# A change to a kernel

A Trainium2 kernel in raw Bass. Each change is traced through the code before it is run; then its result is given, and at the end why.

## The inputs

From the reference program:

~~~python
kernel_name = 'mk_hybrid_d2_jaxref_r8_ac4a48'
~~~

The reference program's inputs, by name, type and shape:

~~~text
L0_attn_a_x: float32 [1, 2048, 128]
L0_attn_a_Wk: float32 [128, 128]
L0_attn_a_Wq: float32 [128, 128]
L0_attn_a_Wv: float32 [128, 128]
L0_attn_a_Wu: float32 [128, 128]
L0_attn_a_bu: float32 [128]
L0_attn_b_norm_g: float32 [128]
L0_attn_b_norm_b: float32 [128]
L0_attn_b_in_proj_w: float32 [512, 128]
L0_attn_b_conv_w: float32 [256, 4]
L0_attn_b_conv_b: float32 [256]
L0_attn_b_x_proj_w: float32 [40, 256]
L0_attn_b_dt_proj_w: float32 [256, 8]
L0_attn_b_dt_proj_b: float32 [256]
L0_attn_b_log_A: float32 [256, 16]
L0_attn_b_Dp: float32 [256]
L0_attn_b_out_proj_w: float32 [128, 256]
L0_ffn_w12: float32 [8, 512, 128]
L0_ffn_w3: float32 [8, 128, 256]
L0_ffn_gate_w: float32 [8, 128]
L1_attn_a_Wq: float32 [128, 128]
L1_attn_a_Wk: float32 [128, 128]
L1_attn_a_Wv: float32 [128, 128]
L1_attn_a_Wo: float32 [128, 128]
L1_attn_a_bo: float32 [128]
L1_attn_b_W_in: float32 [384, 128]
L1_attn_b_W_out: float32 [128, 128]
L1_attn_b_W_g1: float32 [128, 128]
L1_attn_b_W_g2: float32 [128, 128]
L1_attn_b_ln_w: float32 [128]
L1_ffn_gate_w: float32 [16, 128]
L1_ffn_e_bias: float32 [16]
L1_ffn_gate_proj: float32 [16, 64, 128]
L1_ffn_up_proj: float32 [16, 64, 128]
L1_ffn_down_proj: float32 [16, 128, 64]
L1_ffn_shared_gate_w: float32 [64, 128]
L1_ffn_shared_up_w: float32 [64, 128]
L1_ffn_shared_down_w: float32 [128, 64]
~~~

## The kernel

This version passes the check below. Parts that the changes do not touch are left out, as marked.

~~~python
from contextlib import ExitStack
import numpy as np
import concourse.bass as bass
from concourse import mybir
ALU = mybir.AluOpType
ACT = mybir.ActivationFunctionType
F32 = mybir.dt.float32
BF16 = mybir.dt.bfloat16
F32R = mybir.dt.float32r
U32 = mybir.dt.uint32
AX_X = mybir.AxisListType.X
P = 128
T = 2048
NT = T // P
CH = 512
NC_ = T // CH
TPC = CH // P
# ... lines 18 to 34 left out
    def after(self, eng, ins):
        self.mark(ins)
        self.wait(eng)
# ... lines 38 to 47 left out
    def sb(self, name, shape, dt=F32):
# ... lines 49 to 55 left out
class LayerNorm:
    def __init__(self, core, ctx, name, src, out, outT, gain=None, shift=None, banks=(0, 1), high=None):
        nc = core.nc
        self.core, self.src, self.out, self.outT = core, src, out, outT
# ... lines 60 to 78 left out
        nc, line = self.core.nc, self.core.dve_line
# ... lines 80 to 109 left out
    def copy_turned(self, act, chunks):
        nc = self.core.nc
        for c in chunks:
# ... lines 113 to 119 left out
            elif self.shift is None:
                nc.scalar.activation(dst, bank, ACT.Identity, scale=self.gain).then_inc(self.T_ready, 1)
            else:
                nc.scalar.activation(dst, bank, ACT.Identity, bias=self.shift, scale=self.gain).then_inc(self.T_ready, 1)
    def tensor(self, pe, then=lambda c: None):
        nc, core = self.core.nc, self.core
# ... lines 126 to 138 left out
        self.core = core
# ... lines 140 to 165 left out
        self.core, self.src, self.out, self.outT = core, src, out, outT
        self.bank, self.high, self.low = bank, high, low
# ... lines 168 to 182 left out
        nc, line = self.core.nc, self.core.dve_line
# ... lines 184 to 206 left out
        nc, core = self.core.nc, self.core
# ... lines 208 to 215 left out
        bank, cols = self.core.ps[:, self.bank, :], slice(c * CH, (c + 1) * CH)
# ... lines 217 to 223 left out
def softmax_attention(core):
# ... lines 225 to 239 left out
    with ExitStack() as ctx:
        def sb(name, shape, dt=F32):
            return ctx.enter_context(nc.sbuf_tensor(name, shape, dt))
        xn, xnT = core.xn, core.xnT
        ln = LayerNorm(core, ctx, "ln_a", core.x, xn, xnT)
# ... lines 245 to 250 left out
        mx = sb("row_max", [P, NT, 2])
# ... lines 252 to 256 left out
        o_sb = sb("o_sb", [P, CH])
        whole = [probs[:, i, :] for i in range(2)]
        parts = sb("parts", [P, 2, NPART, T], BF16)
        attT, den = sb("attT", [P, T]), xnT
# ... lines 261 to 303 left out
        def _(sp):
# ... lines 305 to 334 left out
            def store_o(head):
                sp.wait_ge(evacuated, head + 1)
                for c in range(NC_):
                    sp.dma_start(od[:, head, :, c * CH:(c + 1) * CH],
                                 o_sb[32 * c:32 * c + VROWS, :]).then_inc(o_stored, 16)
# ... lines 340 to 359 left out
            for which, dst in enumerate((attT, den)):
# ... lines 361 to 368 left out
            sp.dma_start(attT[FULL:P, :].rearrange("s (k n) -> s k n", n=P), late[:, 0, :]).then_inc(late_placed, 16)
        @block.gpsimd
        def _(pool):
# ... lines 372 to 404 left out
            for a in (attT, den):
# ... lines 406 to 418 left out
        def _(pe):
# ... lines 420 to 475 left out
                    pe.wait_ge(exp_done, j * (4 * BODY) + 4 * (m + 1))
                    for c in range(NC_):
                        last = nc.tensor.matmul(core.ps[32 * c:32 * c + VROWS, O_BANK, :], v_head[buf][:, kt, :],
                                                probs[:, m % RING, c * CH:(c + 1) * CH],
                                                start=kt == 0, stop=kt == NT - 1)
                    last.then_inc(pv_done, 1)
            for gs in range(BODY):
                if gs == LAG_S:
                    pe.wait_ge(ones_placed, 16 * NBUF)
                slot(0, gs, True, gs >= LAG_S, gs >= LAG_V)
            with pe.Fori(1, LOOPED) as j:
                for gs in range(BODY):
                    slot(j, gs)
            for gs in range(NT + LAG_V):
                slot(LOOPED, gs, gs < NT, gs < NT + LAG_S)
            core.loaded(pe, "Wu0")
            pe.wait_ge(att_ready, NC_)
            pe.wait_ge(late_placed, 16)
            for g in range(NC_):
                for k in range(TPC):
                    last = nc.tensor.matmul(core.ps[:, g, k * P:(k + 1) * P], tile_of(attT, g * TPC + k), w["Wu0"][:],
                                            start=True, stop=True)
                last.then_inc(out_done, 1)
        @block.scalar
        def _(act):
            ln.scalar(act)
            for which, scale in enumerate((SCALE, 1.0)):
                for c in range(NC_):
                    act.wait_ge(proj, which * NC_ + c + 1)
                    cols = slice(c * CH, (c + 1) * CH)
                    nc.scalar.mul(whole[which][:, cols], core.ps[:, 4 + c, :], scale).then_inc(proj_used, 1)
                    act.wait_ge(proj_used, which * NC_ + c + 1)
                    nc.scalar.copy(parts[:, which, 0, cols], whole[which][:, cols]).then_inc(first_parts, 1)
            for g in range(NC_):
                act.wait_ge(proj, 2 * NC_ + g + 1)
                nc.scalar.copy(v_all[:, g * TPC:(g + 1) * TPC, :],
                               core.ps[:, 4 + g, :].rearrange("p (k d) -> p k d", d=P)).then_inc(proj_used, 1)
            def unit(j, us, first=False):
                if not first:
                    act.wait_ge(pv_done, j * BODY + (us - (RING - 1)))
                for c in range(NC_):
                    n = us * NC_ + c
                    act.wait_ge(s_done, j * (4 * BODY) + (n + 1))
                    nc.scalar.activation(probs[:, us % RING, c * CH:(c + 1) * CH], core.ps[:, S_BANK + n % S_RING, :],
                                         ACT.Exp).then_inc(exp_done, 1)
            def evacuate(head):
                act.wait_ge(pv_done, head * NT + NT)
                if not isinstance(head, int) or head:
                    act.wait_ge(o_stored, head * O_STORE)
                nc.scalar.copy(o_sb[:], core.ps[:, O_BANK, :]).then_inc(evacuated, 1)
            act.wait_ge(core.o_zeroed, 1)
            def body(j, units, first=False):
                for us in range(units):
                    if us % NT == 2 and not (first and us == 2):
                        evacuate(j * NBUF + (us // NT - 1))
                    unit(j, us, first and us < RING)
            body(0, BODY, first=True)
            with act.Fori(1, LOOPED) as j:
                body(j, BODY)
            body(LOOPED, NT)
            evacuate(HEADS - 1)
        @block.vector
        def _(dve):
            line = core.dve_line
            nc.vector.memset(core.ps[:, O_BANK, :], 0.0).then_inc(core.o_zeroed, 1)
            line.after(dve, nc.vector.memset(neg_max[:], 0.0))
            ln.vector(dve)
            for which in range(2):
                base = 3 * NC_ * which
                for step in range(3):
                    for c in range(NC_):
                        cols = slice(c * CH, (c + 1) * CH)
                        rest, (p0, p1, p2) = whole[which][:, cols], (parts[:, which, p, cols] for p in range(NPART))
                        if step == 0:
                            dve.wait_ge(first_parts, which * NC_ + c + 1)
                            ins = nc.vector.tensor_tensor(rest, rest, p0, ALU.subtract)
                        else:
                            dve.wait_ge(split_done, base + (step - 1) * NC_ + c + 1)
                            if step == 1:
                                ins = nc.vector.tensor_copy(p1, rest)
                            else:
                                ins = nc.vector.tensor_tensor(p2, rest, p1, ALU.subtract)
                        ins.then_inc(split_done, 1)
            def maxima(head, first_unit):
                for u in range(NT):
                    for b in range(2):
                        dve.wait_ge(p1_done, first_unit * 2 + (2 * u + b + 1))
                        nc.vector.tensor_reduce(mx[:, u, b:b + 1], core.ps[:, 2 * b:2 * b + 2, :],
                                                mybir.AxisListType.XY, ALU.max).then_inc(max_done, 1)
                dve.wait_ge(max_done, head * (2 * NT) + 2 * NT)
                nc.vector.tensor_reduce(neg_max[:, 0:NT], mx[:], AX_X, ALU.max, negate=True).then_inc(nm_found, 1)
                dve.wait_ge(nm_found, head + 1)
                if not isinstance(head, int) or head:
                    dve.wait_ge(nm_ready, head)
                nc.vector.transpose(nmT[:], neg_max[:]).then_inc(nm_turned, 1)
                dve.wait_ge(nm_turned, head + 1)
            maxima(0, 0)
            with dve.Fori(1, HEADS) as i:
                maxima(i, i * NT)
            for c in range(NC_):
                cols = slice(c * CH, (c + 1) * CH)
                if c == 0:
                    dve.wait_ge(cleared, 2)
                    dve.wait_ge(fin_loaded, 32)
                nc.vector.reciprocal(den[:, cols], den[:, cols]).then_inc(rden_ready, 1)
                dve.wait_ge(rden_ready, c + 1)
                nc.vector.tensor_tensor(attT[:, cols], attT[:, cols], den[:, cols], ALU.mult).then_inc(att_ready, 1)
            dve.wait_ge(late_loaded, 32)
            nc.vector.reciprocal(late[:, 1, :], late[:, 1, :]).then_inc(late_rden, 1)
            dve.wait_ge(late_rden, 1)
            nc.vector.tensor_tensor(late[:, 0, :], late[:, 0, :], late[:, 1, :], ALU.mult).then_inc(late_ready, 1)
            dve.wait_ge(bias_added, NT)
            for g in range(NC_):
                dve.wait_ge(out_done, g + 1)
                xs = core.x[:, g * TPC:(g + 1) * TPC, :]
                line.mark(nc.vector.tensor_tensor(xs, xs, core.ps[:, g, :].rearrange("p (k d) -> p k d", d=P), ALU.add))
            line.wait(dve)
def pick_top(core, dve, scores, top8, keep, work, k):
    nc, line = core.nc, core.dve_line
    ne = scores.shape[-1]
    kth = top8[:, :, k - 1:k].to_broadcast([P, NT, ne])
    line.mark(nc.vector.tensor_tensor(work["gt"][:], scores, kth, ALU.is_gt))
    line.after(dve, nc.vector.tensor_tensor(work["eq"][:], scores, kth, ALU.is_equal))
    line.mark(nc.vector.tensor_tensor_scan(out=work["nth"][:].rearrange("p t e -> p (t e)"),
                                           data0=keep[:].rearrange("p t e -> p (t e)"),
                                           data1=work["eq"][:].rearrange("p t e -> p (t e)"),
                                           initial=0.0, op0=ALU.mult, op1=ALU.add))
    line.after(dve, nc.vector.tensor_reduce(work["above"][:], work["gt"][:], AX_X, ALU.add))
    line.after(dve, nc.vector.tensor_scalar(work["room"][:], work["above"][:], -1.0, float(k), ALU.mult, ALU.add))
    line.after(dve, nc.vector.tensor_tensor(work["nth"][:], work["nth"][:],
                                            work["room"][:].unsqueeze(2).to_broadcast([P, NT, ne]), ALU.is_le))
    line.after(dve, nc.vector.tensor_tensor(work["nth"][:], work["nth"][:], work["eq"][:], ALU.mult))
    line.after(dve, nc.vector.tensor_tensor(work["sel"][:], work["gt"][:], work["nth"][:], ALU.add))
def experts_top2(core, tag):
    nc, w = core.nc, core.w
    NH = H0 // P
    UNITS = E0 * NH
    UP, DOWN = 0, 4
    with ExitStack() as ctx:
        def sb(name, shape, dt=F32):
            return ctx.enter_context(nc.sbuf_tensor(f"{tag}_{name}", shape, dt))
        cut = SplitRows(core, ctx, tag, E0, 2 * H0)
        ln = LayerNorm(core, ctx, f"ln_{tag}", core.x, core.xn, core.xnT, banks=(4, 5), high=cut.x_high)
        xnT = core.xnT
        AHEAD = 4
        scores = sb("scores", [P, NT, E0])
        top8 = sb("top8", [P, NT, 8])
        keep = sb("keep", [P, NT, E0])
        work = {n: sb(n, [P, NT, E0]) for n in ("gt", "eq", "nth", "sel")}
        work.update({n: sb(n, [P, NT]) for n in ("above", "room")})
        expd = sb("expd", [P, NT, E0])
        probs = sb("probs", [P, NT, E0])
        total = sb("total", [P, NT])
        gate = [sb(f"gate{i}", [P, CH]) for i in range(2)]
        hidden = [sb(f"hidden{i}", [P, NH, CH]) for i in range(2)]
        scored = core.sem(f"{tag}_scored")
        exp_in = core.sem(f"{tag}_exp_in")
        exp_out = core.sem(f"{tag}_exp_out")
        up_done = core.sem(f"{tag}_up")
        gate_done = core.sem(f"{tag}_gate")
        hidden_done = core.sem(f"{tag}_hidden")
        down_done = core.sem(f"{tag}_down")
        added = core.sem(f"{tag}_added")
        block = ctx.enter_context(nc.Block())
        @block.tensor
        def _(pe):
            core.loaded(pe, "gate0", "w12", "w3")
            def up(j, u, chunk):
                e, half = u // NH, u % NH
                if isinstance(j, int) and half == 0:
                    pe.wait_ge(cut.w_cut, e + 1)
                if not (isinstance(j, int) and u < 2):
                    pe.wait_ge(hidden_done, j * UNITS + (u - 1))
                for k in range(2):
                    col = (k * NH + half) * P
                    cut.matmul(core.ps[:, UP + 2 * (u % 2) + k, :], e, slice(col, col + P), chunk).then_inc(up_done, 1)
            def down(j, e):
                pe.wait_ge(hidden_done, j * UNITS + (e + 1) * NH)
                if not (isinstance(j, int) and e < 2):
                    pe.wait_ge(added, j * (E0 * TPC) + (e - 1) * TPC)
                for k in range(TPC):
                    for half in range(NH):
                        last = nc.tensor.matmul(core.ps[:, DOWN + e % 2, k * P:(k + 1) * P],
                                                hidden[e % 2][:, half, k * P:(k + 1) * P], w["w3"][:, e, half, :],
                                                start=half == 0, stop=half == NH - 1)
                last.then_inc(down_done, 1)
            def body(j, chunk):
                for e in range(E0):
                    for half in range(NH):
                        if e or not isinstance(j, int):
                            up(j, e * NH + half, chunk)
                    if e:
                        down(j, e - 1)
                down(j, E0 - 1)
            def start(c):
                pe.wait_ge(ln.T_ready, c + 1)
                for t in range(c * TPC, (c + 1) * TPC):
                    last = nc.tensor.matmul(core.ps[:, 7, t * E0:(t + 1) * E0], tile_of(xnT, t), w["gate0"][:],
                                            start=True, stop=True)
                if c == 0:
# ... lines 676 to 768 left out
def selective_scan(core):
    nc, w = core.nc, core.w
    PAD = DCONV - 1
    with ExitStack() as ctx:
        def sb(name, shape, dt=F32):
# ... lines 774 to 777 left out
        ln1 = LayerNorm(core, ctx, "ln_s1", core.x, core.xn, None)
        ln2 = LayerNorm(core, ctx, "ln_s2", core.xn, xn2, xnT, w["norm_g"][:], w["norm_b"][:])
# ... lines 780 to 856 left out
        def _(pool):
# ... lines 858 to 861 left out
            for t in range(NT):
                nc.gpsimd.tensor_tensor(core.x[:, t, :], core.x[:, t, :], core.xn[:, t, :], ALU.add).then_inc(residual, 1)
# ... lines 864 to 964 left out
        def _(act):
# ... lines 966 to 1004 left out
            for n, part in enumerate(parts):
                act.wait_ge(absolute, n + 1)
                nc.scalar.activation(part, part, ACT.Exp, scale=-1.0).then_inc(exp_done, 1)
# ... lines 1008 to 1015 left out
            def body(j):
                act.wait_ge(chunk_ready, j * 2 * ND + 2 * ND)
                for s in range(DS):
                    for d in range(ND):
# ... lines 1020 to 1022 left out
                        nc.scalar.activation(da(u), delta_c[d][:], ACT.Exp,
                                             scale=a_neg[:, d, s:s + 1]).then_inc(da_done, 1)
# ... lines 1025 to 1123 left out
def linear_attention(core):
    nc, w = core.nc, core.w
    SCALE = float(HD) ** -0.5 / P
    with ExitStack() as ctx:
        def sb(name, shape, dt=F32):
            return ctx.enter_context(nc.sbuf_tensor(f"l_{name}", shape, dt))
        ln = LayerNorm(core, ctx, "ln_l", core.x, core.xn, core.xnT)
# ... lines 1131 to 1216 left out
        def _(act):
            ln.scalar(act)
            act.wait_ge(kmax_done, 1)
            nc.scalar.activation(keT[:], core.ps[:, 2:6, :].rearrange("p b n -> p (b n)"), ACT.Exp, bias=k_max[:],
                                 accum_out=k_sum[:]).then_inc(k_exp, 1)
# ... lines 1222 to 1271 left out
def experts_top4(core, tag):
# ... lines 1273 to 1279 left out
    with ExitStack() as ctx:
        def sb(name, shape, dt=F32):
# ... lines 1282 to 1284 left out
        ln = ChunkNorm(core, ctx, f"ln_{tag}", core.x, core.xn, xnT, SCRATCH, cut.x_high, cut.x_low)
# ... lines 1286 to 1415 left out
        def _(act):
            def tanh(c):
                act.wait_ge(scored, c + 1)
                bank = SCRATCH if c else DOWN
                nc.scalar.activation(scores[:, c * TPC:(c + 1) * TPC, :],
                                     core.ps[:, bank, 0:TPC * E1].rearrange("p (t e) -> p t e", e=E1),
                                     ACT.Tanh, scale=0.5).then_inc(tanh_done, 1)
# ... lines 1423 to 1592 left out
def gated_linear_attention(core):
    nc, w = core.nc, core.w
    with ExitStack() as ctx:
        def sb(name, shape, dt=F32):
            return ctx.enter_context(nc.sbuf_tensor(f"g_{name}", shape, dt))
        ln = LayerNorm(core, ctx, "ln_g", core.x, core.xn, core.xnT)
# ... lines 1599 to 1612 left out
        o_gated, o_normed, o_T = core.xn, k_tok, kd[0]
# ... lines 1614 to 1726 left out
        def _(act):
# ... lines 1728 to 1730 left out
            for name in ("lg", "q", "g1", "v", "gate"):
                for c in range(NC_):
# ... lines 1733 to 1736 left out
                    if name == "lg":
                        ins = nc.scalar.activation(fT[:, cols], src, ACT.Tanh, scale=0.5)
# ... lines 1739 to 1742 left out
                    elif name == "gate":
                        ins = nc.scalar.activation(gate[:, c * TPC:(c + 1) * TPC, :], by_tile, ACT.Tanh, scale=0.5)
# ... lines 1745 to 1875 left out
    earlier = np.tril(np.ones((GROUPS, GROUPS), np.float32), -1)
    return {"pick": pick, "masks": np.stack(masks, 1).astype(np.int32),
            "earlier": np.broadcast_to(earlier.reshape(1, -1), (P, GROUPS * GROUPS))}
def stack(nc, x, out, weights, ident, stages):
    with ExitStack() as ctx:
        core = Core(nc, ctx)
        core.ps = ctx.enter_context(nc.psum_tensor("ps", [P, 8, CH], F32))
        core.x = core.sb("x_res", [P, NT, P])
        core.xn = core.sb("xn", [P, NT, P])
        core.xnT = core.sb("xnT", [P, T])
        core.ident = core.sb("ident", [P, P])
        core.one = core.sb("one", [P, 1])
        core.o_zeroed = core.sem("o_zeroed")
# ... lines 1889 to 1899 left out
        core.loaded = loaded
        core.load_weights = load_weights
# ... lines 1902 to 1910 left out
        core.stage_sems = []
# ... lines 1912 to 1932 left out
        return nc.dram_tensor(name, a.shape, mybir.dt.from_np(a.dtype), kind="ExternalInput").ap()
# ... lines 1934 to 1944 left out
~~~

## The check

Each version is built for the chip and then run in the instruction-level simulator with its race detector on. The run must end, and the outputs must be finite and agree with the reference within bounds. A version can fail by a data race, a semaphore race, a deadlock, NaN or inf, wrong values, a read of memory that it has not written, or a refusal by the build. The simulator fills memory that was never written with NaN and refuses most reads of bytes that still belong to an earlier tile.

## Change 1, to the kernel above

~~~diff
--- before.py
+++ after.py
@@ -556,6 +556,8 @@
                             else:
                                 ins = nc.vector.tensor_tensor(p2, rest, p1, ALU.subtract)
                         ins.then_inc(split_done, 1)
+            line.after(dve, nc.vector.tensor_tensor_reduce(out=o_sb[:], in0=core.ps[:, 0, :], in1=xn[:, 0:TPC, :].rearrange("p k d -> p (k d)"), scale=1.0, scalar=-3.0e38,
+                                           op0=ALU.add, op1=ALU.max, accum_out=mx[:, 0, 0:1]))
             def maxima(head, first_unit):
                 for u in range(NT):
                     for b in range(2):
~~~

### Trace

1. The diff has one hunk, in the attention stage's `block.vector` body, between the `split_done` loops and `def maxima`. It adds one `tensor_tensor_reduce`. Inputs are `core.ps[:, 0, :]` (PSUM bank 0, [128, 512] F32) and `xn[:, 0:TPC, :]` flattened to 4*128 = 512. Outputs are `o_sb[:]` ([128, 512]) and `mx[:, 0, 0:1]`. Its only semaphore is the one behind `line.after`, the Vector engine's own line.

2. Are the operands legal? VectorE may take one tensor input from PSUM; here the other is in SBUF. Shapes match at 512 columns, every visible dtype is F32, and both outputs are in SBUF. `xn[:, 0:4, :]` is contiguous along the free dimension, so the flattening holds. No space is added. Nothing printed gives a refusal.

3. Were the inputs written? `ln = LayerNorm(core, ctx, "ln_a", core.x, xn, xnT)` takes the default `banks=(0, 1)`, so its transposes fill banks 0 and 1 and `ln.vector(dve)` comes earlier in this stream. Before the new line the stream passed `first_parts` up to 1*4+3+1 = 8, which follows all q and k projections, and those use `xnT` through `proj`. The normalised rows therefore exist. ScalarE's reading of the turned chunks also precedes, since the projections consume them; its later v copies use banks 4 to 7. No ScalarE access to bank 0 is visible beside the new read.

4. Does the write of `mx[:, 0, 0:1]` collide with the first `tensor_reduce` into `mx[:, u, b:b + 1]` at u=0, b=0? `line.after` marks the instruction and makes the Vector queue wait for its completion. The reduce then overwrites the value, and `neg_max` never sees the added one.

5. Does the write of `o_sb` meet ScalarE's `nc.scalar.copy(o_sb[:], core.ps[:, O_BANK, :])`? The first `evacuate(0)` waits for `pv_done` >= 16. PV needs `exp_done`, and the score pass it follows uses the head's maxima, which this same queue produces after the new instruction has completed. The middle links lie in omitted lines, but the data flow supports the order, and the copy rewrites the tile. `store_o` waits for `evacuated`, so it sends the later contents.

6. Who writes bank 0 next? `maxima(0, 0)` at u=0, b=0 waits for `p1_done` >= 1, then reads `core.ps[:, 0:2, :]`. At b=1 it waits for 2 and reads banks 2 and 3; at u=15, b=1 it waits for 32. So the maxima pass on TensorE fills banks 0 and 1 before its first increment, once q and k parts are available.

7. Does anything hold that first TensorE write until the new read is over? The last signal before the addition is `ins.then_inc(split_done, 1)`, reaching 24 at which=1, step=2, c=3. After 24 the parts are complete and consumers may proceed. The new instruction increments neither `split_done` nor `max_done`; it touches only the Vector line. The first `max_done` comes from the reduce at u=0, b=0, which itself needs `p1_done` >= 1, so TensorE cannot require a `max_done` before its first fill. `nm_found` and `nm_turned` are later still.

8. Could the `line.wait` within `line.after` protect the bank? It holds only VectorE's later instructions. TensorE has its own instruction stream, and in the original code it needs no event from VectorE between `split_done` = 24 and its first bank 0 write. The omitted PE and SP lines may add DMA staging of the parts, which delays the write, but a delay without a wait on this instruction is not an order.

9. What is the collision? The PE matmul for unit 0 writes bank 0 in all quadrants while VectorE may still be reading all 128 partitions of that bank. The Trainium skill's page "PSUM — Partial Sum Buffer" states that two engines on one bank and quadrant at once raise `PSUM_COLLISION`. The earlier waits cover only LayerNorm's use of the bank, and `p1_done` is waited on after the added read.

10. Later trips: `maxima(i, i * NT)` does not contain the addition, so the exposure occurs once, at head 0. Final values would survive, because both outputs are overwritten, and no wait target moves except on the Vector line, whose mark and wait go together. Deadlock and wrong values have no support. The unordered bank 0 read against TensorE's first maxima fill ranks first, and the race detector is expected to report it.

Verdict before the run: it fails with a data race (chance of passing: 8 in 100).

### Result

The version failed with a data race.

~~~text
PsumBankConflict: PSUM bank conflict (core 0): PE WRITE(ps) and the earlier DVE READ(ps) both use PSUM bank 0, partitions 0-31, and nothing orders them: the earlier instruction is DVE instruction #88 and engine PE is only synchronized with DVE instructions through #87.
Prior Instruction I-5188 : DVE TENSOR_TENSOR_REDUCE_ADD_MAX out=[dt.float32@o_sb_set:[[512, 128], [1, 512]], dt.float32@row_max_set:[[32, 128], [1, 1]]] in=[dt.float32@ps_set:[[4096, 128], [1, 512]], dt.float32@xn_set:[[2048, 128], [1, 512]], -300000000000000000000000000000000000000, 1] isa_opcode=174 verify=True op_name=TENSOR_TENSOR_REDUCE_ADD_MAX rd1_en=True subdim=0 shape=CustomDveShape.TTSS imm2=0.0 row=1 perf_max=0 stateful=False 
Current Instruction I-697 :  PE Matmult wait:S[a_stacked0]>=192 out=[dt.float32@ps_set:[[4096, 128], [1, 512]]] in=[dt.bfloat16@k_stack0_set:[[2048, 48], [1, 512]], dt.bfloat16@q_stack0_set:[[2048, 48], [1, 128]]] start_tensor_calc=True stop_tensor_calc=True tile_size=(64, 128) tile_position=(0, 0) 
~~~

## Trying a fix

Step 7 found this fault. DVE instruction #88 is the added bank 0 read; #87 is the last `split_done` instruction, reaching 24. PE Matmult I-697, waiting for `a_stacked0` >= 192, is covered only through #87. Completing the read before that increment supplies the missing order.

~~~diff
--- before.py
+++ after.py
@@ -547,4 +547,7 @@
                         cols = slice(c * CH, (c + 1) * CH)
                         rest, (p0, p1, p2) = whole[which][:, cols], (parts[:, which, p, cols] for p in range(NPART))
+                        if which == 1 and step == 2 and c == NC_ - 1:
+                            line.after(dve, nc.vector.tensor_tensor_reduce(out=o_sb[:], in0=core.ps[:, 0, :], in1=xn[:, 0:TPC, :].rearrange("p k d -> p (k d)"), scale=1.0, scalar=-3.0e38,
+                                                           op0=ALU.add, op1=ALU.max, accum_out=mx[:, 0, 0:1]))
                         if step == 0:
                             dve.wait_ge(first_parts, which * NC_ + c + 1)
@@ -557,6 +560,4 @@
                                 ins = nc.vector.tensor_tensor(p2, rest, p1, ALU.subtract)
                         ins.then_inc(split_done, 1)
-            line.after(dve, nc.vector.tensor_tensor_reduce(out=o_sb[:], in0=core.ps[:, 0, :], in1=xn[:, 0:TPC, :].rearrange("p k d -> p (k d)"), scale=1.0, scalar=-3.0e38,
-                                           op0=ALU.add, op1=ALU.max, accum_out=mx[:, 0, 0:1]))
             def maxima(head, first_unit):
                 for u in range(NT):
~~~

The Vector line is waited on before the final split instruction issues, so the synchronization PE already has with that instruction also covers the bank 0 read. All eight `first_parts` have been seen by then, so LayerNorm's bank use is over. Counts and space stay the same. The remaining risk is a second conflict on `o_sb` or in an omitted line; the order through PE and `pv_done` makes that unlikely. Chance of passing: 92 in 100.

The patched version passed the check.

The run confirms that finishing the bank 0 read before the last split step removes the race, with no second fault; the patched version was not run on a chip. It cures the fault and keeps the whole change. The final `split_done` increment, and what waits for it, now waits for the read, so that overlap is given up. That LayerNorm's bank use is over rests partly on left-out lines. A TensorE wait for the read's completion, placed before the first matmul of the maxima pass into bank 0, would also serve.

## Why change 1 failed

When one engine reads a PSUM bank and another engine later writes the same quadrant of it, the write must be ordered after the end of that read, directly or through other engines. Before the change VectorE had no access to bank 0 between its last split step and the maxima pass, which waits for `p1_done`, so TensorE's order after the split steps was enough.

The PSUM page says the hardware does not arbitrate: TensorE writing while VectorE reads one bank and quadrant raises `PSUM_COLLISION` and corrupts the read. A chip would be exposed if the two overlap. The staging DMAs may delay the matmul past the read, and the read's result is overwritten; not run.

The trace in hindsight. The trace reached the real cause, and steps 7 and 8 decided it. The message does not show the count of 24. Steps 3, 5 and 6 leaned on omitted TensorE lines for the projection and score order, and step 8 guessed at DMA staging. The wait on `a_stacked0` and the operands `k_stack0` and `q_stack0` fit that staging, and the bound at DVE instruction #87 settles that it carries no order from the new read. The failing message left the doubt of step 5 about `o_sb` open; the patched version keeps that write, only slightly earlier, and passed, which supports the order that the step inferred.

To carry over. When a PSUM read is added after a queue's last signal to TensorE, check that the next matmul into the same bank and quadrant is held, directly or through other engines, by a signal that comes only once the read has completed; a wait on the reader's own queue does not by itself hold TensorE.
